# A change to a kernel

A Trainium2 kernel in raw Bass. Each change is traced through the code before it is run; then its result is given, and at the end why.

## The inputs

From the reference program:

~~~python
kernel_name = 'mk_xattn_ffn_d1_seqx_r8_5f9640'
~~~

The reference program's inputs, by name, type and shape:

~~~text
x: float32 [64, 128, 128]
ctx_768: float32 [64, 77, 96]
L0_xattn_W_d2v: float32 [128, 96]
L0_xattn_b_d2v: float32 [128]
L0_xattn_W_img: float32 [128, 128]
L0_xattn_b_img: float32 [128]
L0_xattn_W_txt: float32 [128, 128]
L0_xattn_b_txt: float32 [128]
L0_xattn_W_att0: float32 [64, 128]
L0_xattn_b_att0: float32 [64]
L0_xattn_W_att1: float32 [64, 128]
L0_xattn_b_att1: float32 [64]
L0_xattn_W_f1: float32 [512, 256]
L0_xattn_b_f1: float32 [512]
L0_xattn_W_f2: float32 [128, 512]
L0_xattn_b_f2: float32 [128]
L0_ffn_router_w: float32 [8, 128]
L0_ffn_W1: float32 [8, 128, 512]
L0_ffn_b1: float32 [8, 512]
L0_ffn_W2: float32 [8, 512, 128]
L0_ffn_b2: float32 [8, 128]
~~~

## The kernel

This version passes the check below. Parts that the changes do not touch are left out, as marked.

~~~python
from contextlib import ExitStack
import numpy as np
import concourse.bass as bass
from concourse import mybir
F32 = mybir.dt.float32
BF16 = mybir.dt.bfloat16
I32 = mybir.dt.int32
I16 = mybir.dt.int16
ALU = mybir.AluOpType
ACT = mybir.ActivationFunctionType
AX = mybir.AxisListType.X
P = 128
B = 64
S = 128
E = 128
CT = 77
DC = 96
KV = 64
FF = 512
NC = FF // P
NX = 8
T = B * S
GB = 4
G = B // GB
GT = GB * S
GC = GB * CT
CP = 112
CJ = B * CT // CP
CAP = int(np.ceil(T / NX * 1.25))
NT = T // P + NX
USED = NT - 1
RING = 12
DEPTH = 4
LAG = 10
HS = G // 2
SC = 16
NQ = CJ // 4
QC = 4 * CP
NP = 4
PC = B * CT // NP
XP = 8
OWN = (0, 3, 6)
AG = 5
GR = 4
XW = E + 2
MAGIC = 12582912.0
EPS = 1e-5
LEVELS = 7
HALF = 4 ** LEVELS
HT = 16
FAR = 32768
WIDTHS = (DC, E, E, E, E, NC * 2 * E, FF)
COUNTS = (E * DC, E * E, E * E, KV * E, KV * E, FF * 2 * E, E * FF)
D2V, IMG, TXT, ATT0, ATT1, F1, F2 = range(7)
NSMALL = 7 + NC + 3
Q_CTX, Q_VIS, Q_IMG, Q_X, Q_CAT, Q_H = range(6)
def wait(eng, sem, value):
    if not isinstance(value, int) or value > 0:
        eng.wait_ge(sem, value)
def wait_alone(eng, sem, value, passed):
    if not isinstance(value, int) or value > 0:
        eng.wait_ge(sem, value)
        eng.sem_inc(passed, 1)
def for_loop(eng, start, end, body):
    with eng.Fori(start, end) as i:
        body(i)
class Chain:
    def __init__(self, eng, sem):
        self.eng, self.sem, self.base, self.count = eng, sem, 0, 0
    def link(self, ins):
        ins.then_inc(self.sem, 1)
        self.count += 1
    def join(self):
        self.eng.wait_ge(self.sem, self.base + self.count)
    def loop(self, start, end, per, body):
        first = self.base + self.count
        with self.eng.Fori(start, end) as i:
            self.base, self.count = (i - start) * per + first, 0
            body(i)
            assert self.count == per, self.count
        self.base, self.count = first + (end - start) * per, 0
def xattn_moe(nc, x, ctx_in, weights, biases, router_w, W1, b1, W2, b2, out):
    rows = nc.dram_tensor("token_rows", (T, XW), F32).ap()
    with ExitStack() as stack:
        def sb(name, shape, dtype=F32):
            return stack.enter_context(nc.sbuf_tensor(name, shape, dtype))
        def sem(name):
            return stack.enter_context(nc.semaphore(name))
        psum = stack.enter_context(nc.psum_tensor("psum", [P, 8, 512], F32))
# ... lines 90 to 110 left out
        attT = sb("attT", [P, 2, 2, KV], BF16)
        f1T = sb("f1T", [P, 2, FF], BF16)
        f2T = sb("f2T", [P, NC, E], BF16)
        small_w = sb("small_w", [NX + NX * NC, E])
# ... lines 115 to 146 left out
        def take(n):
            at[0] += n
            return keys[:, at[0] - n:at[0]]
        fused0 = [take(GT) for _ in range(GR)]
        fused1 = [take(GT) for _ in range(GR)]
        kT = [[take(GC) for _ in range(GR)] for _ in range(2)]
        ktok = [[take(GB * P)[0:CT + 1, :] for _ in range(n)] for n in (2, GR)]
        qb_f = qb[:, :].bitcast(F32)
        prob = [[qb_f[:, (2 * l + n) * GC:(2 * l + n + 1) * GC].rearrange("p (b c) -> p b c", b=GB)
                 for n in range(2)] for l in range(2)]
        probT = [sb(f"probT{l}", [CT + 1, GT]) for l in range(2)]
# ... lines 158 to 167 left out
        def route(n):
            return big[:, n * 512:(n + 1) * 512]
# ... lines 170 to 174 left out
        def take_f(n):
            cut[0] += n
            return xqT_f[:, cut[0] - n:cut[0]]
# ... lines 178 to 223 left out
        s_tr = sem("transposed")
        s_trc = sem("transposed_copied")
        s_trd = sem("transposed_copied_vector")
        s_mm = sem("linear_done")
# ... lines 228 to 312 left out
        WOFF = [sum(WIDTHS[:k]) for k in range(7)]
        def wslice(t, k):
            return t[0:KV if k in (ATT0, ATT1) else P, WOFF[k]:WOFF[k] + WIDTHS[k]]
        def bank(n, width=512, rows_=P):
            return psum[0:rows_, n, 0:width]
        def bank_b(n):
            return psum[:, n, :].bitcast(BF16)
        def c4(i):
            return bass.ds(i * GC, GC)
        def g4(i):
            return bass.ds(i * GT, GT)
        def attention_steps(loop, step):
            for t in range(GR - 1):
                step(t, t, t)
            loop(1, G // GR, lambda r: [step(r * GR + (n - 1), (n - 1) % GR, G - 2) for n in range(GR)])
            for t in range(G - 1, G + 3):
                step(t, t % GR, t)
        def hidden_steps(loop, step):
            for t in range(-1, 5):
                step(t, t % 2, t)
            loop(0, (G - 6) // 2, lambda r: [step(r * 2 + (5 + n), (5 + n) % 2, G - 2) for n in range(2)])
            for t in range(G - 1, G + 4):
                step(t, t % 2, t)
# ... lines 336 to 376 left out
        def _(pool):
# ... lines 378 to 391 left out
            for m in (ident, ident_b):
                pool.affine_select(out=m[:, :], in_=m[:, :], compare_op=ALU.not_equal, fill=1.0, base=0,
                                   pattern=[[-1, P]], channel_multiplier=1).then_inc(s_const, 1)
            pool.affine_select(out=not_before_b[:, :], in_=not_before_b[:, :], compare_op=ALU.is_gt, fill=-1.0, base=0,
                               pattern=[[1, P]], channel_multiplier=-1).then_inc(s_const, 1)
            for d in range(-(P // NX) + 1, P // NX):
                pool.affine_select(out=same_expert[:, :], in_=same_expert[:, :], compare_op=ALU.not_equal, fill=1.0,
                                   base=NX * d, pattern=[[-1, P]], channel_multiplier=1).then_inc(s_cc, 1)
                pool.wait_ge(s_cc, 5 + d + P // NX)
# ... lines 401 to 412 left out
            pool.iota(tile_no[:, :], pattern=[[1, NT]], base=0, channel_multiplier=0,
                      allow_small_or_imprecise_dtypes=True).then_inc(s_const, 1)
            pool.iota(tile_no_b[:, :], pattern=[[1, NT]], base=0, channel_multiplier=0,
                      allow_small_or_imprecise_dtypes=True).then_inc(s_const, 1)
            pool.iota(row_no_b[:, :], pattern=[[1, P]], base=0, channel_multiplier=0,
                      allow_small_or_imprecise_dtypes=True).then_inc(s_const, 1)
            pool.iota(part_no[:, :], pattern=[[0, 1]], base=0, channel_multiplier=1,
                      allow_small_or_imprecise_dtypes=True).then_inc(s_const, 1)
            pool.iota(turn_no[:, :], pattern=[[1, B]], base=1, channel_multiplier=0,
                      allow_small_or_imprecise_dtypes=True).then_inc(s_const, 1)
            pool.wait_ge(s_mmc, 2 * NQ + 2)
            v = feat[:, :].rearrange("p (b a c) -> p b a c", b=B, a=CT // 11)
            so_far = qb_f[:, 4 * GC:4 * GC + B * 11].rearrange("p (b c) -> p b c", b=B)
            parts = [v[:, :, a, :] for a in range(CT // 11)] + [so_far[:, :, c] for c in range(1, 11)]
            for n, new in enumerate(parts[1:]):
# ... lines 428 to 432 left out
            def norm(l, i, n):
                pool.wait_ge(s_r[l], i + 1)
                pr = prob[l][n % 2]
                pool.tensor_tensor(pr, pr, arec[:, l, :].unsqueeze(2).to_broadcast([P, GB, CT]), ALU.mult
                                   ).then_inc(s_p[l], 1)
            def residual(i):
                xr = xall[:, bass.ds(i * GB, GB), 0:E]
                pool.tensor_tensor(xr, xr, bf2[:, :].unsqueeze(1).to_broadcast([P, GB, E]), ALU.add).then_inc(s_res, 1)
            def step(t, n, last):
                if last < G:
                    norm(0, t, n)
                if 2 <= last < G + 2:
                    norm(1, t - 2, n + 2)
                if last < G:
                    residual(t)
            pool.wait_ge(s_small, 16 * NSMALL)
# ... lines 449 to 458 left out
            def gather(a):
                n = a % RING
                wait(pool, s_prep, a - RING + 1)
                pool.indirect_dma_start(xg[n], None, rows, bass.IndirectOffsetOnAxis(ap=src_of[:, a:a + 1], axis=0)
                                        ).then_inc(s_g[n], 16)
            def scatter(a):
                n = a % RING
                pool.wait_ge(s_y, a + 1)
                pool.indirect_dma_start(out_rows, bass.IndirectOffsetOnAxis(ap=dst_of[:, a:a + 1], axis=0), y[n], None,
                                        bounds_check=T - 1, oob_is_err=False).then_inc(s_o[n], 16)
# ... lines 469 to 476 left out
        def _(act):
            def linear(src_bank, dst, k, b):
                return act.activation(dst, src_bank, ACT.Identity, bias=bcol[:, b:b + 1], scale=scale[:, k:k + 1])
# ... lines 480 to 484 left out
            def scale_up(dst, src, k, done):
                act.activation(dst, src, ACT.Identity, bias=magic[0:dst.shape[0], :],
                               scale=inv[0:dst.shape[0], k:k + 1]).then_inc(done, 1)
            act.wait_ge(s_const, 15)
            act.activation(warm[:, :], magic[0:1, :], ACT.Identity, scale=0.0)
# ... lines 490 to 497 left out
            act.copy(attT[:, :, :, :], bank_b(0)[:, 3 * P:4 * P].rearrange("p (l k) -> p l k", l=2)
                     .unsqueeze(2).to_broadcast([P, 2, 2, KV])).then_inc(s_wT, 1)
            for k in range(NQ):
                act.wait_ge(s_tr, k + 1)
                act.copy(qa[0:DC, QC * k:QC * k + QC], bank_b(3 + k % 2)[0:DC, 0:QC]).then_inc(s_trc, 1)
            def linears(first, k):
                for n in range(NQ):
                    act.wait_ge(s_mm, first + n + 1)
                    linear(bank(5 + (first + n) % 2, QC), feat[:, QC * n:QC * n + QC], k, k).then_inc(s_mmc, 1)
# ... lines 507 to 509 left out
            act.wait_ge(s_wtr, 2)
            act.copy(f1T[:, :, :], bank_b(1).rearrange("p (h f) -> p h f", h=2)).then_inc(s_wT, 1)
            act.wait_ge(s_wtr, 3)
            act.copy(f2T[:, :, :], bank_b(2)[:, 0:FF].rearrange("p (c d) -> p c d", c=NC)).then_inc(s_wT, 1)
            act.wait_ge(s_wtr, 4)
            act.copy(small_wT[:, :], bank(7, NX + NX * NC)).then_inc(s_wT, 1)
            act.copy(rw_wide[:, P - NX:P], psum[:, 7, 0:NX]).then_inc(s_rw, 1)
            act.wait_ge(s_var, 1)
            act.activation(tmp[:, 3, :], tmp[:, 2, :], ACT.Sqrt).then_inc(s_std, 1)
            def normalise(n):
                act.wait_ge(s_rs0, 2)
                for t in range(n * XP, (n + 1) * XP):
                    m = act.activation(xn[:, t, :], xall[:, t, 0:E], ACT.Identity, bias=tmp[:, 0, t:t + 1],
                                       scale=xall[:, t, E + 1:E + 2])
                m.then_inc(s_xn, 1)
            for n in range(3):
                normalise(n)
            act.wait_ge(s_inv, Q_VIS + 1)
            for n in range(NP):
                scale_up(scaled[:, PC * n:PC * n + PC], feat[:, PC * n:PC * n + PC], Q_VIS, s_fs)
            act.wait_ge(s_sc, 2)
            linears(NQ, IMG)
            for n in range(3, AG):
                normalise(n)
            act.wait_ge(s_inv, Q_IMG + 1)
            for n in range(NP):
                scale_up(scaled[:, PC * n:PC * n + PC], feat[:, PC * n:PC * n + PC], Q_IMG, s_fs)
            def scale_tokens(k, done):
                act.wait_ge(s_inv, k + 1)
                w = T // XP
                for n in range(XP):
                    if n not in OWN:
                        scale_up(big[:, w * n:w * n + w], big[:, w * n:w * n + w], k, done)
            act.activation(warm[:, :], magic[0:1, :], ACT.Exp, scale=0.0)
            scale_tokens(Q_X, s_xs)
            w = T // XP
            for n in range(XP // 2):
                act.wait_ge(s_tr, NQ + n + 1)
                act.copy(xqT[:, w * n:w * n + w], bank_b(n)).then_inc(s_trc, 1)
            act.sem_inc(s_pt[0], 1)
            act.sem_inc(s_pt[1], 1)
            def operands(i, n):
                act.wait_ge(s_fmm, i + 1)
                wait(act, s_up[0], i - (GR - 2))
                linear(bank(0), fused0[n % GR], TXT, TXT).then_inc(s_f, 1)
                for l in range(2):
                    act.wait_ge(s_kmm[l], i + 1)
                    wait(act, s_smm[l], i - (GR - 1))
                    linear(bank(1 + l, GC), kT[l][n % GR], ATT0 + l, ATT0 + l).then_inc(s_k[l], 1)
            def key_tokens(i, n):
                act.wait_ge(s_kt, i + 1)
                for l in range(2):
                    wait(act, s_av[l], i - (GR - 2) if l else i)
                    v = bank(7, GB * P, CT).rearrange("p (b l k) -> p b l k", b=GB, l=2)[:, :, l:l + 1, :]
                    m = act.activation(ktok[l][n % (GR if l else 2)][0:CT, :].rearrange("p (b a k) -> p b a k", b=GB, a=2),
                                       v.to_broadcast([CT, GB, 2, KV]), ACT.Copy,
                                       scale=scale[0:CT, ATT0 + l:ATT0 + l + 1])
                m.then_inc(s_ktc, 1)
            def exp(l, i, n):
                act.wait_ge(s_sub[l], i + 2)
                pr = prob[l][n % 2]
                act.activation(pr, pr, ACT.Exp, scale=float(E) ** -0.5).then_inc(s_e[l], 1)
            def probs_out(l, i):
                act.wait_ge(s_t[l], i + 2)
                act.wait_ge(s_av[l], i + 1)
                act.copy(probT[l][0:CT, :], bank(3 + l, 512, CT)).then_inc(s_pt[l], 1)
            def step(t, n, last):
                if 1 <= last < G + 1:
                    probs_out(0, t - 1)
                if last < G:
                    exp(0, t, n)
                if 3 <= last:
                    probs_out(1, t - 3)
                if 2 <= last < G + 2:
                    exp(1, t - 2, n + 2)
                if last < G - 1:
                    operands(t + 1, n + 1)
                if last < G:
                    key_tokens(t, n)
            act.wait_ge(s_sc, 4)
            act.wait_ge(s_p1, 2)
            operands(0, 0)
            attention_steps(lambda a, b, body: for_loop(act, a, b, body), step)
            scale_tokens(Q_CAT, s_cs)
            with act.Fori(0, G // 2) as r:
                for n in range(2):
                    for pair in range(2):
                        act.wait_ge(s_h, (r * 2 + n) * 2 + (pair + 1))
                        act.copy(hint[pair][:, bass.ds(r * 2 + n, 1), :, :].rearrange("p g c n -> p (g c) n"),
                                 psum[:, 4 * n + 2 * pair:4 * n + 2 * pair + 2, :]).then_inc(s_hcp, 1)
            act.wait_ge(s_sc, 6)
            def relu(h, c):
                products = hint[c // 2][:, 2 * h:2 * h + 2, c % 2, :]
                act.activation(u[h % 2][:, c, :].rearrange("p (g n) -> p g n", g=2), products, ACT.Relu,
                               bias=h_bias[:, c:c + 1], scale=h_scale[:, :]).then_inc(s_relu, 1)
            def sqrt2(k):
                act.wait_ge(s_var2, k + 1)
                act.activation(tmp[:, 3, 0:SC], tmp[:, 2, 0:SC], ACT.Sqrt).then_inc(s_std2, 1)
            def x1T_out(i):
                act.wait_ge(s_x2t, i + 1)
                wait(act, s_lt, i - 1)
                act.copy(xsT[i % 2], bank(2 + i % 2)).then_inc(s_x2c, 1)
            for h in range(-1, HS + 1):
                if h + 1 < HS:
                    wait(act, s_hq, h)
                    relu(h + 1, 0)
                    relu(h + 1, 1)
                if h >= 1:
                    x1T_out(2 * h - 2)
                    if h % 2 == 1 and h >= 3:
                        sqrt2((h - 3) // 2)
                if h + 1 < HS:
                    relu(h + 1, 2)
                    relu(h + 1, 3)
                if h >= 1:
                    x1T_out(2 * h - 1)
            act.wait_ge(s_lt, G)
            act.copy(route(9), bank(4)).then_inc(s_ltc, 1)
            sqrt2(B // SC - 1)
            act.wait_ge(s_d, 1)
            act.activation(route(0), route(0), ACT.Exp).then_inc(s_ex, 1)
            for i in range(B // HT):
                act.wait_ge(s_ht, i + 1)
                act.activation(hot_tile[:, i * HT:(i + 1) * HT, 0, :], hot[:, i * HT:(i + 1) * HT, :], ACT.Copy,
                               scale=part_no[:, :]).then_inc(s_hp, 1)
            def gathered_out(a, n):
                act.wait_ge(s_gt, a + 1)
                wait(act, s_l1, a - (DEPTH - 1))
                act.copy(gT[n % DEPTH], bank(n % 2, P)).then_inc(s_gc, 1)
            def hidden_out(a, n):
                act.wait_ge(s_l1, a + 1)
                wait(act, s_l2, a - (DEPTH - 1))
                for c in range(NC - 1):
                    m = act.activation(hT[n % DEPTH][:, P * c:P * c + P], bank(2 + n % 2)[:, P * c:P * c + P],
                                       ACT.Relu, bias=b1_now[n % DEPTH][:, c:c + 1])
                m.then_inc(s_hc, 1)
            gathered_out(0, 0)
            gathered_out(1, 1)
            for a in range(RING):
                gathered_out(a + 2, a + 2)
                hidden_out(a, a)
            with act.Fori(1, NT // RING - 1) as r:
                for n in range(RING):
                    gathered_out(r * RING + (n + 2), n + 2)
                    hidden_out(r * RING + n, n)
            for a in range(NT - RING, USED):
                if a + 2 < USED:
                    gathered_out(a + 2, a + 2)
                hidden_out(a, a)
        @block.tensor
        def _(pe):
            pe.sem_inc(s_trc, 2)
            pe.sem_inc(s_mmc, 2)
            def spread_max(k):
                pe.wait_ge(s_amax, k + 1)
                pe.transpose(psum[0:1, 7, 0:P], amax[:, k:k + 1], ident[:, :]).then_inc(s_grow, 1)
                pe.wait_ge(s_gm, k + 1)
                pe.matmul(psum[:, 7, P + k:P + k + 1], ones[0:1, :], gmax[0:1, k:k + 1],
                          start=True, stop=True).then_inc(s_gcol, 1)
            pe.wait_ge(s_const, 15)
            spread_max(Q_CTX)
            pe.wait_ge(s_wsum, 7)
            pe.matmul(bank(6, 7), ones[:, :], wsum[:, :], start=True, stop=True).then_inc(s_wtot, 1)
            pe.wait_ge(s_wq, 5)
            for k in (D2V, IMG, TXT):
                pe.transpose(bank_b(0)[0:WIDTHS[k], P * k:P * k + P], wslice(wq, k), ident_b[:, :])
            pe.transpose(bank_b(0)[:, 3 * P:3 * P + KV], wslice(wq, ATT0), ident_b[0:KV, 0:KV])
            pe.transpose(bank_b(0)[:, 3 * P + KV:4 * P], wslice(wq, ATT1), ident_b[0:KV, 0:KV]).then_inc(s_wtr, 1)
            cq = ctx_q.rearrange("p (j d) -> p j d", j=CJ)
            for k in range(NQ):
                pe.wait_ge(s_trc, k + 1)
                pe.wait_ge(s_cq, (4 * k + 3) * NP // CJ + 1)
                for j in range(4):
                    m = pe.transpose(bank_b(3 + k % 2)[0:DC, CP * j:CP * j + CP], cq[:, 4 * k + j, :],
                                     ident_b[0:CP, 0:CP])
                m.then_inc(s_tr, 1)
            pe.wait_ge(s_wq, 7)
            f1q = wslice(wq, F1).rearrange("p (c h i) -> p c h i", c=NC, h=2)
            for c in range(NC):
                for h in range(2):
                    m = pe.transpose(bank_b(1)[:, h * FF + c * P:h * FF + c * P + P], f1q[:, c, h, :], ident_b[:, :])
            m.then_inc(s_wtr, 1)
            f2q = wslice(wq, F2).rearrange("p (c i) -> p c i", c=NC)
            for c in range(NC):
                m = pe.transpose(bank_b(2)[:, c * P:c * P + P], f2q[:, c, :], ident_b[:, :])
            m.then_inc(s_wtr, 1)
            pe.wait_ge(s_small, 16 * NSMALL)
            pe.wait_ge(s_inv, Q_CTX + 1)
            pe.wait_ge(s_rwm, 1)
            pe.transpose(bank(7, NX + NX * NC), small_w[:, :], ident[0:NX + NX * NC, 0:NX + NX * NC]).then_inc(s_wtr, 1)
            def linears(first, w, src, pieces=None):
                for n in range(NQ):
                    pe.wait_ge(s_mmc, first + n + 1)
                    if pieces is not None:
                        pe.wait_ge(pieces, (QC * n + QC - 1) // PC + 1)
                    pe.matmul(bank(5 + (first + n) % 2, QC), w, src[:, QC * n:QC * n + QC],
                              start=True, stop=True).then_inc(s_mm, 1)
            pe.wait_ge(s_wT, 3)
            pe.wait_ge(s_trc, NQ + 2)
            linears(0, wT[0:DC, 0:P], qa[0:DC, :])
            pe.wait_ge(s_wT, 6)
            pe.wait_ge(s_rw, 1)
            spread_max(Q_VIS)
            linears(NQ, wT[:, P:2 * P], qb, s_vq)
            spread_max(Q_IMG)
            spread_max(Q_X)
            pe.wait_ge(s_trc, NQ + 2)
            pe.wait_ge(s_mmc, 2 * NQ + 2)
            w = T // XP
            for n in range(XP):
                pe.wait_ge(s_xq, n + 1)
                for j in range(B // XP):
                    m = pe.transpose(bank_b(n)[:, P * j:P * j + P], tok_b[:, w * n + P * j:w * n + P * j + P],
                                     ident_b[:, :])
                m.then_inc(s_tr, 1)
            for l in range(2):
                pe.sem_inc(s_av[l], 1)
                pe.sem_inc(s_t[l], 1)
            def project(i):
                wait(pe, s_f, i)
                pe.matmul(bank(0), wT[:, 2 * P:3 * P], xqT[:, g4(i)], start=True, stop=True).then_inc(s_fmm, 1)
            def keys_product(l, i):
                wait(pe, s_sub[l], i + 1 if l == 0 else i - 1)
                wait(pe, s_k[l], i)
                pe.matmul(bank(1 + l, GC), attT[:, l, :, :].rearrange("p a k -> p (a k)"), qa[:, c4(i)],
                          start=True, stop=True).then_inc(s_kmm[l], 1)
            def key_tokens_product(i, n):
                wait(pe, s_ktc, i)
                for b in range(GB):
                    m = pe.matmul(bank(7, GB * P, CT)[:, P * b:P * b + P].rearrange("p (l k) -> p l k", l=2),
                                  qa[:, bass.ds(i * GC + CT * b, CT)], attT[:, :, 0, :], start=True, stop=True)
                m.then_inc(s_kt, 1)
            def scores(l, i, n, keys_read):
                pe.wait_ge(s_f if l == 0 else s_up[0], i + 1 + l)
                pe.wait_ge(s_k[l], keys_read)
                src = fused1 if l else fused0
                for b in range(GB):
                    m = pe.matmul(bank(1 + l)[:, CT * b:CT * b + CT], src[n % GR][:, P * b:P * b + P],
                                  kT[l][n % GR][:, CT * b:CT * b + CT], start=True, stop=True)
                m.then_inc(s_smm[l], 1)
            def turn(l, i, n):
                pe.wait_ge(s_p[l], i + 1)
                pe.wait_ge(s_pt[l], i + 1)
                for b in range(GB):
                    m = pe.transpose(bank(3 + l, 512, CT)[:, P * b:P * b + P], prob[l][n % 2][:, b, :], ident[:, :])
                m.then_inc(s_t[l], 1)
            def attend(l, i, n):
                pe.wait_ge(s_pt[l], i + 2)
                pe.wait_ge(s_ktc, i + 1)
                pe.wait_ge(s_up[l], i + 1)
                for b in range(GB):
                    m = pe.matmul(bank(5 + l)[:, P * b:P * b + P],
                                  ktok[l][n % (GR if l else 2)][:, P * b:P * b + P],
                                  probT[l][:, P * b:P * b + P], start=True, stop=True)
                m.then_inc(s_av[l], 1)
            def step(t, n, last):
                if last < G:
                    scores(0, t, n, t + 1)
                if 2 <= last < G + 2:
                    scores(1, t - 2, n + 2, t + 1 if last < G else G)
                if 1 <= last < G + 1:
                    turn(0, t - 1, n + 1)
                if 3 <= last:
                    turn(1, t - 3, n + 1)
                if last < G - 1:
                    project(t + 1)
                    keys_product(0, t + 1)
                if 1 <= last < G + 1:
                    attend(0, t - 1, n - 1)
                if last < G - 1:
                    keys_product(1, t + 1)
                if 3 <= last:
                    attend(1, t - 3, n - 3)
                if last < G:
                    key_tokens_product(t, n)
            pe.wait_ge(s_trd, XP // 2)
            pe.wait_ge(s_trc, NQ + 2 + XP // 2)
            pe.wait_ge(s_iq, NP)
            pe.wait_ge(s_p1, 2)
            pe.wait_ge(s_ktb, 16 * (2 + GR))
            keys_product(0, 0)
            keys_product(1, 0)
            project(0)
            attention_steps(lambda a, b, body: for_loop(pe, a, b, body), step)
            spread_max(Q_CAT)
            def hidden(i, c, b):
                pe.matmul(bank(b), f1T[:, 0, P * c:P * c + P], tok_b[:, g4(i)], start=True, stop=False)
                return pe.matmul(bank(b).rearrange("p (b s) -> p b s", b=GB), f1T[:, 1, P * c:P * c + P],
                                 avg_q[:, bass.ds(i * GB, GB)].unsqueeze(2).to_broadcast([P, GB, S]),
                                 start=False, stop=True)
            pe.sem_inc(s_hcp, 4)
            def hidden_chunks(i, n, r):
                if n == 0:
                    pe.wait_ge(s_catq, r + 2)
                for pair in range(2):
                    pe.wait_ge(s_hcp, i * 2 + (pair + 1))
                    hidden(i, 2 * pair, 4 * n + 2 * pair)
                    hidden(i, 2 * pair + 1, 4 * n + 2 * pair + 1).then_inc(s_h, 1)
            with pe.Fori(0, G // 2) as r:
                for n in range(2):
                    hidden_chunks(r * 2 + n, n, r)
            spread_max(Q_H)
            def out_product(i):
                pe.wait_ge(s_hq, i // 2 + 1)
                wait(pe, s_x1, i - 1)
                for b in range(GB):
                    at = (i % 2) * GT + P * b
                    for c in range(NC):
                        m = pe.matmul(bank(i % 2)[:, P * b:P * b + P], hq[i // 2 % 2][:, c, at:at + P], f2T[:, c, :],
                                      start=(c == 0), stop=(c == NC - 1))
                m.then_inc(s_f2, 1)
            def turn_x1(i):
                pe.wait_ge(s_x1, i + 1)
                wait(pe, s_x2c, i - 1)
                for b in range(GB):
                    m = pe.transpose(bank(2 + i % 2)[:, P * b:P * b + P], xall[:, i * GB + b, 0:E], ident[:, :])
                m.then_inc(s_x2t, 1)
            def logits(i):
                pe.wait_ge(s_x2c, i + 1)
                pe.matmul(bank(4), rw_wide[:, P - NX - NX * i:2 * P - NX - NX * i], xsT[i % 2], start=i == 0,
                          stop=i == G - 1).then_inc(s_lt, 1)
            pe.wait_ge(s_rw, 1)
            for i in range(G + 2):
                if i < G:
                    out_product(i)
                if 1 <= i <= G:
                    turn_x1(i - 1)
                if i >= 2:
                    logits(i - 2)
            pe.wait_ge(s_ltc, 1)
            for b in range(GB):
                m = pe.transpose(bank(5)[:, P * b:P * b + P], route(9)[:, P * b:P * b + P], ident[:, :])
            m.then_inc(s_lg, 1)
            pe.wait_ge(s_v, 1)
            for n in range(4):
                m = pe.transpose(bank(0)[:, P * n:P * n + P], route(2)[:, P * n:P * n + P], ident[:, :])
            m.then_inc(s_vt, 1)
            with pe.Fori(0, 2 * LEVELS) as k:
                pe.wait_ge(s_cnt, k + 1)
                pe.matmul(bank(1, 3), same_expert[:, :], cnt[:, :], start=True, stop=True).then_inc(s_cnt2, 1)
            pe.wait_ge(s_thr, 1)
            pe.transpose(psum[0:1, 2, 0:P], thr[:, :], ident[:, :]).then_inc(s_thr_r, 1)
            pe.wait_ge(s_thr_c, 1)
            pe.matmul(bank(3, NX), ones[0:1, :], t64[0][0:1, 0:NX], start=True, stop=True).then_inc(s_thr_s, 1)
            above, ties, final = (tok_b[:, n * 512:(n + 1) * 512] for n in range(3))
            pe.wait_ge(s_ms, 1)
            pe.matmul(bank(4), ones_b[:, :], above, start=True, stop=True)
            pe.matmul(bank(5), ones_b[:, :], ties, start=True, stop=True)
            pe.matmul(bank(6), not_before_b[:, :], ties, start=True, stop=True).then_inc(s_ps, 1)
            pe.wait_ge(s_ms, 2)
            pe.matmul(bank(0), ones_b[:, :], final, start=True, stop=True)
            pe.matmul(bank(1), not_before_b[:, :], final, start=True, stop=True).then_inc(s_ps, 1)
            def place(i):
                pe.wait_ge(s_hr, i + 1)
                pe.wait_ge(s_hp, i + 1)
                pe.wait_ge(s_hu, i + 1)
                rows_, tiles = hot_row[:, i * HT:(i + 1) * HT, :], hot_tile[:, i * HT:(i + 1) * HT, :, :]
                for t in range(HT):
                    m = pe.matmul(bank(2, 2 * NT), rows_[:, t, :], tiles[:, t, :, :].rearrange("p a c -> p (a c)"),
                                  start=i == 0 and t == 0, stop=i == B // HT - 1 and t == HT - 1)
                m.then_inc(s_inv_mm, 1)
            for i in range(B // HT):
                place(i)
            pe.wait_ge(s_idx, 3)
            pe.wait_ge(s_moe, 16 * 10)
            def turn_rows(a, n):
                pe.wait_ge(s_prep, a + 1)
                wait(pe, s_gc, a - 1)
                pe.transpose(bank(n % 2, P), gn[n % DEPTH], ident[:, :]).then_inc(s_gt, 1)
            def layer1(a, n):
                pe.wait_ge(s_gc, a + 1)
                wait(pe, s_hc, a - 1)
                wait(pe, s_hd, a - 1)
                for c in range(NC):
                    dst = bank(2 + n % 2)[:, P * c:P * c + P] if c < NC - 1 else bank(6 + n % 2, P)
                    m = pe.matmul(dst, w1_now[n % DEPTH][:, P * c:P * c + P], gT[n % DEPTH], start=True, stop=True)
                m.then_inc(s_l1, 1)
            def layer2(a, n):
                e = pe.value_load(expert_of[0:1, bass.ds(a, 1)], min_val=0, max_val=NX - 1)
                pe.wait_ge(s_hc, a + 1)
                pe.wait_ge(s_hd, a + 1)
                wait(pe, s_y, a - 1)
                for c in range(NC):
                    m = pe.matmul(bank(4 + n % 2, E), hT[n % DEPTH][:, P * c:P * c + P],
                                  w2s[:, bass.ds(e, 1), c, :].rearrange("p e d -> p (e d)"),
                                  start=(c == 0), stop=(c == NC - 1))
                m.then_inc(s_l2, 1)
            turn_rows(0, 0)
            turn_rows(1, 1)
            for a in range(RING):
                turn_rows(a + 2, a + 2)
                layer1(a, a)
                if a >= 2:
                    layer2(a - 2, a - 2)
            with pe.Fori(1, NT // RING - 1) as r:
                for n in range(RING):
                    turn_rows(r * RING + (n + 2), n + 2)
                    layer1(r * RING + n, n)
                    layer2(r * RING + (n - 2), n - 2)
            for a in range(NT - RING, USED + 2):
                if a + 2 < USED:
                    turn_rows(a + 2, a + 2)
                if a < USED:
                    layer1(a, a)
                layer2(a - 2, a - 2)
        @block.vector
        def _(dve):
            ch = Chain(dve, s_dve)
            def do(ins):
                ch.link(ins)
                ch.join()
            def global_scale(k, uses, meanwhile=(None, None)):
                if meanwhile[0]:
                    meanwhile[0]()
                dve.wait_ge(s_grow, k + 1)
                dve.tensor_reduce(gmax[0:1, k:k + 1], psum[0:1, 7, 0:P], AX, ALU.max).then_inc(s_gm, 1)
                if meanwhile[1]:
                    meanwhile[1]()
                dve.wait_ge(s_gcol, k + 1)
                do(dve.tensor_scalar(iscale[:, k:k + 1], psum[:, 7, P + k:P + k + 1], 1e-8, 1.0 / 127.0,
                                     ALU.max, ALU.mult))
                dve.reciprocal(inv[:, k:k + 1], iscale[:, k:k + 1]).then_inc(s_inv, 1)
                for w in uses:
                    ins = dve.tensor_tensor(scale[:, w:w + 1], ws[:, w:w + 1], iscale[:, k:k + 1], ALU.mult)
                    if w == uses[-1]:
                        ins.then_inc(s_sc, 1)
            def layer_norm_steps(st, mean, n, ready, count, done):
                me, m2e, mo, m2o = (st[:, :, j] for j in (1, 2, 4, 5))
                a, b_, v = tmp[:, 0, 0:n], tmp[:, 1, 0:n], tmp[:, 2, 0:n]
                def sums():
                    dve.wait_ge(ready, count)
                    ch.link(dve.tensor_tensor(a, me, mo, ALU.add))
                    ch.link(dve.tensor_tensor(b_, me, mo, ALU.subtract))
                    ch.link(dve.tensor_tensor(v, m2e, m2o, ALU.add))
                def square():
                    ch.join()
                    dve.tensor_scalar(mean, a, 0.5, None, ALU.mult).then_inc(s_mean, 1)
                    ch.link(dve.tensor_tensor(b_, b_, b_, ALU.mult))
                def combine():
                    ch.join()
                    ch.link(dve.scalar_tensor_tensor(v, b_, float(E) / 4, v, ALU.mult, ALU.add))
                def finish():
                    ch.join()
                    dve.tensor_scalar(v, v, 1.0 / E, EPS, ALU.mult, ALU.add).then_inc(done, 1)
                return sums, square, combine, finish
            w = CJ * DC // NP
            dve.wait_ge(s_const, 13)
            for n in range(NP):
                dve.wait_ge(s_ctx[n], 16)
                ch.link(dve.tensor_reduce(part[0:CP, 0, n:n + 1], ctx_raw[0:CP, w * n:w * n + w], AX, ALU.max,
                                          apply_absolute_value=True))
            ch.join()
            dve.tensor_reduce(amax[0:CP, Q_CTX:Q_CTX + 1], part[0:CP, 0, 0:NP], AX, ALU.max).then_inc(s_amax, 1)
            def weight_sums(which):
                dve.wait_ge(s_w, 16 * 7)
                for k in which:
                    rows_ = KV if k in (ATT0, ATT1) else P
                    dve.tensor_reduce(wsum[0:rows_, k:k + 1], wslice(wraw, k), AX, ALU.add,
                                      apply_absolute_value=True).then_inc(s_wsum, 1)
            def ctx_magic_off(n):
                dve.wait_ge(s_fs, n + 1)
                dve.tensor_scalar(ctx_q[:, w * n:w * n + w], ctx_raw[0:CP, w * n:w * n + w], MAGIC, None, ALU.subtract
                                  ).then_inc(s_cq, 1)
            global_scale(Q_CTX, [], (None, lambda: weight_sums(range(F1))))
            weight_sums((F1, F2))
            ctx_magic_off(0)
            dve.wait_ge(s_wtot, 1)
            do(dve.tensor_tensor(ws[:, :], bank(6, 7), inv_counts[:, :], ALU.mult))
            do(dve.tensor_scalar(ws[:, :], ws[:, :], 1e-5, None, ALU.max))
            dve.tensor_tensor(scale[:, D2V:D2V + 1], ws[:, D2V:D2V + 1], iscale[:, Q_CTX:Q_CTX + 1], ALU.mult
                              ).then_inc(s_sc, 1)
            ch.link(dve.tensor_scalar(wlim[:, 0, :], ws[:, :], 0.5, None, ALU.mult))
            do(dve.tensor_scalar(wlim[:, 1, :], ws[:, :], -0.5, None, ALU.mult))
            def ternary(which):
                for k in which:
                    rows_ = KV if k in (ATT0, ATT1) else P
                    ch.link(dve.tensor_scalar(wslice(wneg, k), wslice(wraw, k), wlim[0:rows_, 1, k:k + 1], None,
                                              ALU.is_lt))
                ch.join()
                for k in which:
                    rows_ = KV if k in (ATT0, ATT1) else P
                    dve.scalar_tensor_tensor(wslice(wq, k), wslice(wraw, k), wlim[0:rows_, 0, k:k + 1], wslice(wneg, k),
                                             ALU.is_gt, ALU.subtract).then_inc(s_wq, 1)
            ternary(range(F1))
            for n in range(1, NP):
                ctx_magic_off(n)
            ternary((F1, F2))
            dve.wait_ge(s_small, 16 * NSMALL)
            do(dve.tensor_reduce(rw_mean[:, 0:1], small_w[0:NX, :], AX, ALU.add))
            do(dve.tensor_scalar(rw_mean[:, 1:2], rw_mean[:, 0:1], 1.0 / E, None, ALU.mult))
            dve.tensor_scalar(small_w[0:NX, :], small_w[0:NX, :], rw_mean[:, 1:2], None, ALU.subtract).then_inc(s_rwm, 1)
            for n in range(XP):
                dve.wait_ge(s_x[n], 16)
                for t in range(B // XP * n, B // XP * (n + 1)):
                    m = dve.bn_stats(stats[:, t, :], xall[:, t, 0:E])
            m.then_inc(s_bn0, 1)
            for small in layer_norm_steps(stats[:, :, :], xall[:, :, E], B, s_bn0, 1, s_var):
                small()
            def less_mean(n):
                t = slice(n * 2 * GB, (n + 1) * 2 * GB)
                ch.link(dve.tensor_tensor(xn[:, t, :], xall[:, t, 0:E], xall[:, t, E:E + 1].to_broadcast([P, 2 * GB, E]),
                                          ALU.subtract))
            def over_deviation(n):
                t = slice(n * 2 * GB, (n + 1) * 2 * GB)
                ch.link(dve.tensor_tensor(xn[:, t, :], xn[:, t, :],
                                          xall[:, t, E + 1:E + 2].to_broadcast([P, 2 * GB, E]), ALU.mult))
            def maxima(first, pieces=range(NP)):
                for n in pieces:
                    dve.wait_ge(s_mmc, first + 2 + -(-PC * (n + 1) // QC))
                    ch.link(dve.tensor_reduce(part[:, 0, n:n + 1], feat[:, PC * n:PC * n + PC], AX, ALU.max,
                                              apply_absolute_value=True))
                ch.join()
            def take_magic_off(dst, first, done, meanwhile=()):
                for n in range(NP):
                    if n < len(meanwhile):
                        meanwhile[n]()
                    dve.wait_ge(s_fs, first + n + 1)
                    dve.tensor_scalar(dst[:, PC * n:PC * n + PC], scaled[:, PC * n:PC * n + PC], MAGIC, None,
                                      ALU.subtract).then_inc(done, 1)
# ... lines 1029 to 1042 left out
            def ln_max(n, lo, hi):
                ch.link(dve.tensor_reduce(part[:, 1, n:n + 1], big[:, lo * T // XP:hi * T // XP], AX, ALU.max,
                                          apply_absolute_value=True))
            ln_max(0, AG, XP)
            maxima(NQ)
            dve.tensor_reduce(amax[:, Q_IMG:Q_IMG + 1], part[:, 0, 0:NP], AX, ALU.max).then_inc(s_amax, 1)
            dve.wait_ge(s_xn, 3)
# ... lines 1050 to 1056 left out
            def quantise_tokens(k, scaled_, done):
                w, waits = T // XP, 0
                for n in range(XP):
                    v = big[:, w * n:w * n + w]
                    if n in OWN:
                        dve.wait_ge(s_inv, k + 1)
                        do(dve.tensor_scalar(v, v, inv[:, k:k + 1], MAGIC, ALU.mult, ALU.add))
                    else:
                        waits += 1
                        dve.wait_ge(scaled_, waits)
                    dve.tensor_scalar(tok_b[:, w * n:w * n + w], v, MAGIC, None, ALU.subtract).then_inc(done, 1)
            quantise_tokens(Q_X, s_xs, s_xq)
            w = T // XP
            for n in range(XP // 2, XP):
                dve.wait_ge(s_tr, NQ + n + 1)
                dve.tensor_copy(xqT[:, w * n:w * n + w], bank_b(n)).then_inc(s_trd, 1)
            for l in range(2):
                dve.sem_inc(s_sub[l], 1)
                dve.sem_inc(s_up[l], 1)
            def scores_in(l):
                return bank(1 + l, GC).rearrange("p (b c) -> p b c", b=GB)
            def maximum(l, i):
                dve.wait_ge(s_smm[l], i + 1)
                dve.tensor_reduce(amx[:, l, :], scores_in(l), AX, ALU.max).then_inc(s_mx[l], 1)
            def less_max(l, i, n):
                dve.wait_ge(s_mx[l], i + 1)
                wait(dve, s_t[l], i)
                dve.tensor_tensor(prob[l][n % 2], scores_in(l), amx[:, l, :].unsqueeze(2).to_broadcast([P, GB, CT]),
                                  ALU.subtract).then_inc(s_sub[l], 1)
            def total(l, i, n):
                dve.wait_ge(s_e[l], i + 1)
                dve.tensor_reduce(asum[:, l, :], prob[l][n % 2], AX, ALU.add).then_inc(s_sum[l], 1)
            def invert(l, i):
                dve.wait_ge(s_sum[l], i + 1)
                wait(dve, s_p[l], i)
                dve.reciprocal(arec[:, l, :], asum[:, l, :]).then_inc(s_r[l], 1)
            def update(l, i, n):
                dve.wait_ge(s_av[l], i + 2)
                dst, src = (big[:, g4(i)], fused1[n % GR]) if l else (fused1[n % GR], fused0[n % GR])
                dve.scalar_tensor_tensor(dst, bank(5 + l), 0.1, src, ALU.mult, ALU.add).then_inc(s_up[l], 1)
            def maximum_fused(i):
                dve.wait_ge(s_up[1], i + 2)
                dve.tensor_reduce(part[:, 2, bass.ds(i, 1)], big[:, g4(i)], AX, ALU.max,
                                  apply_absolute_value=True).then_inc(s_fm, 1)
            def step(t, n, last):
                first, second = last < G, 2 <= last < G + 2
                if first:
                    maximum(0, t)
                if second:
                    maximum(1, t - 2)
                if first:
                    less_max(0, t, n)
                if second:
                    less_max(1, t - 2, n + 2)
                if first:
                    total(0, t, n)
                if second:
                    total(1, t - 2, n + 2)
                if first:
                    invert(0, t)
                if second:
                    invert(1, t - 2)
                if 1 <= last < G + 1:
                    update(0, t - 1, n - 1)
                if 3 <= last:
                    update(1, t - 3, n - 3)
                    maximum_fused(t - 3)
            attention_steps(lambda a, b, body: for_loop(dve, a, b, body), step)
            dve.wait_ge(s_avg, CT // 11 - 1 + 10)
            do(dve.tensor_scalar(avg[:, :], avg[:, :], 1.0 / CT, None, ALU.mult))
            ch.link(dve.tensor_reduce(part[:, 3, 0:1], avg[:, :], AX, ALU.max, apply_absolute_value=True))
            dve.wait_ge(s_fm, G)
            ch.join()
# ... lines 1130 to 1161 left out
            def quantise_hidden(h):
                dve.wait_ge(s_relu, (h + 1) * NC)
                wait(dve, s_f2, 2 * h - 2)
                dve.tensor_scalar(hq[h % 2], u[h % 2], MAGIC, MAGIC, ALU.add, ALU.subtract).then_inc(s_hq, 1)
            def x1(i):
                xr = xall[:, i * GB:(i + 1) * GB, 0:E]
                dve.wait_ge(s_f2, i + 1)
                dve.scalar_tensor_tensor(xr, bank(i % 2).rearrange("p (b d) -> p b d", b=GB), scale[:, F2:F2 + 1],
                                         xr, ALU.mult, ALU.add).then_inc(s_x1, 1)
            small = []
            def half_statistics(i):
                dve.wait_ge(s_x1, i + 1)
                for b in range(GB):
                    if small:
                        small.pop(0)()
                    m = dve.bn_stats(stats[:, i * GB + b, :], xall[:, i * GB + b, 0:E])
                m.then_inc(s_bn, 1)
            def statistics(k):
                t = slice(k * SC, (k + 1) * SC)
                return layer_norm_steps(stats[:, t, :], xall[:, t, E], SC, s_bn, (k + 1) * (SC // GB), s_var2)
            def inverse_deviation(k):
                dve.wait_ge(s_std2, k + 1)
                dve.wait_ge(s_mean, k + 2)
                dve.reciprocal(xall[:, k * SC:(k + 1) * SC, E + 1], tmp[:, 3, 0:SC]).then_inc(s_rs, 1)
# ... lines 1186 to 1201 left out
            def v3(ap):
                return ap.rearrange("p (t e) -> p t e", e=NX)
            def over_e(ap):
                return ap.unsqueeze(2).to_broadcast([P, B, NX])
            def over_t(ap):
                return ap.unsqueeze(1).to_broadcast([P, B, NX])
            def by_group(ap):
                return ap.rearrange("p (g b) -> p g b", b=GB)
# ... lines 1210 to 1248 left out
            def search(n):
                ch.link(dve.memset(thr[:, :], 0.0))
                do(dve.tensor_copy(cand[:, :], steps[:, 0, 3:6]))
                level(0, n * LEVELS + 1)
                ch.loop(0, (LEVELS - 1) // 3, 4 * 3,
                        lambda r: [level(r * 3 + k, r * 3 + (k + n * LEVELS + 1)) for k in (1, 2, 3)])
                do(dve.tensor_scalar(half[:, n:n + 1], thr[:, :], 1.0 / HALF, None, ALU.mult))
# ... lines 1256 to 1266 left out
            def et(ap):
                return ap.rearrange("p (e t) -> p t e", e=NX)
            ch.link(dve.tensor_tensor(et(above), v3(route(2)), over_t(thr8[:, :]), ALU.is_gt))
            do(dve.tensor_tensor(v3(route(0)), v3(route(2)), over_t(thr8[:, :]), ALU.is_equal))
            dve.tensor_tensor(et(ties), v3(route(0)), v3(route(1)), ALU.mult).then_inc(s_ms, 1)
            def earlier(columns, rows_, full):
                do(dve.tensor_tensor_scan(full, seg[:, :], columns, 0.0, ALU.mult, ALU.add))
                do(dve.tensor_tensor(v3(route(7)), et(full), et(rows_), ALU.add))
            dve.wait_ge(s_ps, 1)
# ... lines 1276 to 1305 left out
            def one_hots(i):
                t = slice(i * HT, (i + 1) * HT)
                dve.tensor_tensor(hot[:, t, :], tile_no_b[:, :].unsqueeze(1).to_broadcast([P, HT, NT]),
                                  t64[4][:, t].unsqueeze(2).to_broadcast([P, HT, NT]), ALU.is_equal).then_inc(s_ht, 1)
                dve.tensor_tensor(hot_row[:, t, :], row_no_b[:, :].unsqueeze(1).to_broadcast([P, HT, P]),
                                  t64[5][:, t].unsqueeze(2).to_broadcast([P, HT, P]), ALU.is_equal).then_inc(s_hr, 1)
# ... lines 1312 to 1342 left out
            def hidden_out(a, n):
                dve.wait_ge(s_l1, a + 1)
                wait(dve, s_l2, a - (DEPTH - 1))
                c = NC - 1
                dve.tensor_scalar(hT[n % DEPTH][:, P * c:P * c + P], bank(6 + n % 2, P),
                                  b1_now[n % DEPTH][:, c:c + 1], 0.0, ALU.add, ALU.max).then_inc(s_hd, 1)
            def result(a, n):
                dve.wait_ge(s_l2, a + 1)
                dve.tensor_tensor(y[n % RING], bank(4 + n % 2, E), y[n % RING], ALU.add).then_inc(s_y, 1)
# ... lines 1352 to 1358 left out
            def body(r):
                for n in range(RING):
                    prepare(r * RING + (n + 3), n + 3, (r + ((n + 3) // RING + 1)) * 16)
                    hidden_out(r * RING + n, n)
                    result(r * RING + (n - 2), n - 2)
# ... lines 1364 to 1370 left out
_WEIGHTS = ["d2v", "img", "txt", "att0", "att1", "f1", "f2"]
def kernel(**inputs):
# ... lines 1373 to 1376 left out
    def given(name):
        a = np.ascontiguousarray(inputs[name])
        arrays[f"in_{name}"] = a
        return nc.dram_tensor(f"in_{name}", a.shape, mybir.dt.from_np(a.dtype), kind="ExternalInput").ap()
# ... lines 1381 to 1383 left out
    out = nc.dram_tensor("out_0", (B, S, E), F32, kind="ExternalOutput").ap()
# ... lines 1385 to 1388 left out
~~~

## The check

Each version is built for the chip and then run in the instruction-level simulator with its race detector on. The run must end, and the outputs must be finite and agree with the reference within bounds. A version can fail by a data race, a semaphore race, a deadlock, NaN or inf, wrong values, a read of memory that it has not written, or a refusal by the build. The simulator fills memory that was never written with NaN and refuses most reads of bytes that still belong to an earlier tile.

## Change 1, to the kernel above

~~~diff
--- before.py
+++ after.py
@@ -711,8 +711,12 @@
             pe.wait_ge(s_rw, 1)
             spread_max(Q_VIS)
             linears(NQ, wT[:, P:2 * P], qb, s_vq)
+            def keep_busy(n, columns):
+                for _ in range(n):
+                    pe.matmul(columns, f1T[:, 0, 0:P], f1T[:, 0, 0:columns.shape[-1]], start=True, stop=True)
             spread_max(Q_IMG)
             spread_max(Q_X)
+            keep_busy(4, bank(3))
             pe.wait_ge(s_trc, NQ + 2)
             pe.wait_ge(s_mmc, 2 * NQ + 2)
             w = T // XP
@@ -722,6 +726,8 @@
                     m = pe.transpose(bank_b(n)[:, P * j:P * j + P], tok_b[:, w * n + P * j:w * n + P * j + P],
                                      ident_b[:, :])
                 m.then_inc(s_tr, 1)
+            pe.wait_ge(s_trc, NQ + 2 + 1)
+            keep_busy(4, bank(0))
             for l in range(2):
                 pe.sem_inc(s_av[l], 1)
                 pe.sem_inc(s_t[l], 1)
@@ -739,6 +745,8 @@
                     m = pe.matmul(bank(7, GB * P, CT)[:, P * b:P * b + P].rearrange("p (l k) -> p l k", l=2),
                                   qa[:, bass.ds(i * GC + CT * b, CT)], attT[:, :, 0, :], start=True, stop=True)
                 m.then_inc(s_kt, 1)
+            def fill(n):
+                keep_busy(n, bank(1)[:, GC + 4:512])
             def scores(l, i, n, keys_read):
                 pe.wait_ge(s_f if l == 0 else s_up[0], i + 1 + l)
                 pe.wait_ge(s_k[l], keys_read)
@@ -763,17 +771,25 @@
                                   probT[l][:, P * b:P * b + P], start=True, stop=True)
                 m.then_inc(s_av[l], 1)
             def step(t, n, last):
+                if last < GR - 1:
+                    fill(6)
                 if last < G:
                     scores(0, t, n, t + 1)
                 if 2 <= last < G + 2:
                     scores(1, t - 2, n + 2, t + 1 if last < G else G)
+                if 1 <= last < GR - 1:
+                    fill(6)
                 if 1 <= last < G + 1:
                     turn(0, t - 1, n + 1)
                 if 3 <= last:
                     turn(1, t - 3, n + 1)
+                if last < GR - 1:
+                    fill(4)
                 if last < G - 1:
                     project(t + 1)
                     keys_product(0, t + 1)
+                if 1 <= last < GR - 1:
+                    fill(4)
                 if 1 <= last < G + 1:
                     attend(0, t - 1, n - 1)
                 if last < G - 1:
@@ -790,8 +806,11 @@
             keys_product(0, 0)
             keys_product(1, 0)
             project(0)
+            fill(6)
             attention_steps(lambda a, b, body: for_loop(pe, a, b, body), step)
+            keep_busy(5, bank(0))
             spread_max(Q_CAT)
+            keep_busy(10, bank(0))
             def hidden(i, c, b):
                 pe.matmul(bank(b), f1T[:, 0, P * c:P * c + P], tok_b[:, g4(i)], start=True, stop=False)
                 return pe.matmul(bank(b).rearrange("p (b s) -> p b s", b=GB), f1T[:, 1, P * c:P * c + P],
@@ -809,6 +828,7 @@
                 for n in range(2):
                     hidden_chunks(r * 2 + n, n, r)
             spread_max(Q_H)
+            keep_busy(17, bank(0))
             def out_product(i):
                 pe.wait_ge(s_hq, i // 2 + 1)
                 wait(pe, s_x1, i - 1)
~~~

### Trace

1. The hunks, in order.
- H1: defines `keep_busy`, matmuls of `f1T[:, 0, 0:P]` against `f1T[:, 0, 0:columns.shape[-1]]` with `start=True, stop=True` and no semaphore. It adds 4 of them into `bank(3)` after `spread_max(Q_X)`.
- H2: adds `pe.wait_ge(s_trc, NQ + 2 + 1)` and 4 matmuls into `bank(0)` after the token transposes.
- H3: defines `fill`, whose target is `bank(1)[:, GC + 4:512]`.
- H4: calls `fill` in `step` when `last < GR - 1`, so for t = 0, 1, 2.
- H5: adds `fill(6)` after `project(0)`, and 5 and 10 matmuls into `bank(0)` around `spread_max(Q_CAT)`.
- H6: adds 17 matmuls into `bank(0)` after `spread_max(Q_H)`.

2. Constants. GC = 4·77 = 308. CJ = 64·77/112 = 44, so NQ = 11. G = 16, GR = 4, XP = 8. The fill columns are 312..511, 200 fp32 values, on all 128 partitions of bank 1.

3. Operands. `f1T` is bf16 [128, 2, 512] in SBUF. The stationary operand is 128×128. The moving operand is 512 or 200 wide, the output is fp32 in one bank, and all of this is legal. Is `f1T` written before the first read? ACT's increments of `s_wT` come in queue order, and the last three printed are the `f1T`, `f2T` and `small_wT` copies. PE runs `pe.wait_ge(s_wT, 6)` before the second `linears`, ahead of every `keep_busy`. The operands hold data.

4. H1, bank 3. The earlier readers are the ACT copies `act.copy(qa[...], bank_b(3 + k % 2)...)`, 11 increments of `s_trc` on top of the 2 from `pe.sem_inc(s_trc, 2)`. PE already passed `pe.wait_ge(s_trc, NQ + 2)` (13) before `linears(0, ...)`, so those reads are complete. The next write is the transpose into `bank_b(3)` at n = 3. It follows on PE and covers all 8·128 bf16 columns. Matmuls complete in program order, so the garbage is overwritten before `s_tr` rises.

5. H2, bank 0. The ACT copy of `bank_b(0)` at n = 0 is increment number 14 = NQ + 3, which is what the new wait asks for. That copy needs `s_tr >= 12`, given by PE's n = 0 transposes issued earlier, and ACT's `scale_tokens(Q_X, s_xs)` does not depend on anything later on PE. No cycle forms. ACT is the only engine incrementing `s_trc` after the start, so 14 names that copy. The remaining copies read banks 1..7. `project(0)` later overwrites bank 0 with `start=True`. This hunk is ordered.

6. H5, first fill. PE's order is `keys_product(0, 0)`, `keys_product(1, 0)`, `project(0)`, `fill(6)`.
- `keys_product(0, 0)` writes `bank(1, GC)`, columns 0..307, and increments `s_kmm[0]` to 1.
- ACT `operands(0, 0)` waits `s_fmm >= 1`, reads bank 0, waits `s_kmm[0] >= 1`, then runs `linear(bank(1 + l, GC), kT[l]...)`. That reads bank 1, columns 0..307, all partitions, and increments `s_k[0]`.
- `fill(6)` has no wait of its own. The first PE wait on `s_k[0]` is `pe.wait_ge(s_k[l], keys_read)` inside `scores(0, 0, 0, 1)`.
- That wait comes after this `fill(6)` and after the `fill(6)` at the head of `step(0)`.

Is anything left to order the 12 fill writes against ACT's read of bank 1? The waits before them (`s_trd`, `s_trc`, `s_iq`, `s_p1`, `s_ktb`, `s_sub[0] >= 1`) all precede `keys_product(0, 0)`. ACT does not wait on the fills either: its waits on `s_fmm` and `s_kmm[0]` are met by matmuls issued before them. The two accesses are unordered.

7. Do the disjoint columns, 312..511 against 0..307, make this safe? The Trainium skill, page "PSUM — Partial Sum Buffer", states that two engines on one bank × 32-partition quadrant at once raise `PSUM_COLLISION`. It states this also when they touch disjoint columns of the bank, and its rule is to guard by bank × quadrant, not by address. Both accesses cover all four quadrants of bank 1. This is a bank conflict with no semaphore between the two sides.

8. H4, step t = 0. After `scores(0, 0, ...)` writes bank 1 and raises `s_smm[0]` to 1, DVE reads the bank twice:
- `maximum(0, 0)` reads `scores_in(0)` = `bank(1, GC)`.
- `less_max(0, 0, 0)` reads it again and raises `s_sub[0]` to 2.

PE next issues `fill(4)` at once, before `project(1)` and `keys_product(0, 1)`. The wait `wait(pe, s_sub[l], i + 1 ...)`, here `s_sub[0] >= 2`, sits inside `keys_product(0, 1)`, after the fill. So `fill(4)` writes bank 1 immediately behind the scores matmuls, when DVE has just been released to read it. This is a second conflict, and overlap in time is likely.

9. Steps t = 1 and 2.
- The opening `fill(6)` precedes the wait `s_k[0] >= t + 1`, while ACT reads the keys of `keys_product(0, t)` from bank 1.
- The `fill(6)` after scores meets DVE's `maximum(0, t)`.
- The `fill(4)` after `keys_product(0, t + 1)` meets ACT's `operands(t + 1)` read.

The loop passes `last = G - 2 = 14` and the tail steps pass 15..18, so no fill is issued there.

10. Values, leaving collisions aside. A `start=True` matmul clears the written-bits of the bank, not the data. Every matmul into bank 1 in this phase is a single one with `start=True, stop=True`, so no accumulation group is broken. Nobody reads columns 312..511 in this phase. The arithmetic is untouched.

11. H5, bank 0 after attention. The last ACT read of bank 0 is `operands(15)`, which raises `s_f` to 16. `scores(0, 15, ...)` waits `s_f >= 16`, so both `keep_busy` runs follow it. `spread_max(Q_CAT)` uses bank 7 only. `hidden` then starts bank 0 with `start=True`. No reader is exposed.

12. H6, bank 0 after the hidden loop. The last use of banks 0–1 is r = 7, n = 0, pair 0 (i = 14). Its ACT copy is copy 29, which brings `s_hcp` to 4 + 29 = 33. PE's largest wait is i = 15, pair 1: `s_hcp >= 32`, one short. The order therefore has to come through `spread_max(Q_H)`'s wait on `s_amax`. The DVE lines that raise it for Q_H are left out, so this hunk stays undecided. It comes later in the run in any case.

13. Weighing. The build should accept the operands, and no added wait forms a cycle (step 5). The fills in bank 1 are unordered against ACT and DVE reads of the same bank × quadrants on every schedule, first at the `fill(6)` after `project(0)` against ACT's `linear(bank(1, GC), kT[0][0], ...)`. The case for a pass is that the bytes are disjoint. The check counts a PSUM bank conflict as a race, so the forecast is a data race at the start of the attention phase.

Verdict before the run: it fails with a data race (chance of passing: 14 in 100).

### Result

The version failed with a data race.

~~~text
PsumBankConflict: PSUM bank conflict (core 0): Activation READ(psum) and the earlier PE WRITE(psum) both use PSUM bank 1, partitions 0-31, and nothing orders them: the earlier instruction is PE instruction #180 and engine Activation is only synchronized with PE instructions through #168.
Prior Instruction I-2123 :  PE Matmult out=[dt.float32@psum_set+824:[[4096, 128], [1, 200]]] in=[dt.bfloat16@f1T_set:[[1024, 128], [1, 200]], dt.bfloat16@f1T_set:[[1024, 128], [1, 128]]] start_tensor_calc=True stop_tensor_calc=True tile_size=(128, 128) tile_position=(0, 0) 
Current Instruction I-1175 : ACT Activation wait:S[keys_product0]>=1 out=[dt.float32@keys_set+4096:[[9856, 128], [1, 308]]] in=[dt.float32@psum_set+512:[[4096, 128], [1, 308]], dt.float32@bcol_set+3:[[9, 128], [1, 1]], dt.float32@scale_set+3:[[7, 128], [1, 1]], 0] func=ActivationFunctionType.Identity  update:S[keys_ready0]++1
~~~

## Trying a fix

Steps 6 to 9 found this: PE #180, I-2123 at `psum_set+824`, is a `fill` in bank 1; I-1175 is ACT's `operands(0, 0)` read at `psum_set+512`. Every `fill` needs a bank without readers; bank 6 has none until `attend(1, 0)`, which one target line supplies.

~~~diff
--- before.py
+++ after.py
@@ -747,5 +747,5 @@
                 m.then_inc(s_kt, 1)
             def fill(n):
-                keep_busy(n, bank(1)[:, GC + 4:512])
+                keep_busy(n, bank(6)[:, GC + 4:512])
             def scores(l, i, n, keys_read):
                 pe.wait_ge(s_f if l == 0 else s_up[0], i + 1 + l)
~~~

Before the first `fill`, PE waits `s_trd >= 4`, so DVE's copy of bank 6 is complete. All fills end with t = 2, and `attend(1, 0)` at t = 3 precedes DVE's next read through `s_av[1] >= 2`. Counts and widths stay the same. The remaining risk is the 17 matmuls into bank 0 after `spread_max(Q_H)`: their order against ACT's copy 29 likely comes through left-out DVE waits. Chance of passing: 91 in 100.

The patched version passed the check.

The run confirms that the fills pass in bank 6; it was not run on a chip. The patch cures the fault: no other engine touches that bank while they run, and no wait is added. It gives up no part of the change. Waits on `s_k[0]` and `s_sub[0]` before the fills could guard bank 1 instead, but would hold back the filler. The forecast's remark on `spread_max(Q_H)` guesses at left-out lines, and the 17 matmuls after it were not tested alone.

## Why change 1 failed

Two engines must be ordered per bank × quadrant, even on disjoint columns, by the Trainium skill, "PSUM — Partial Sum Buffer". Before the change, PE's `s_k[0]` wait in `scores` and its `s_sub[0]` wait in `keys_product` guarded bank 1.

A chip would be harmed whenever the two accesses overlap: that page gives status 1004 and mostly wrong data for the colliding reader (not run on a chip).

The trace in hindsight. The forecast before the run of change 1 was right. Steps 6 and 7 decided it and hold: they named the unordered pair, counted the 12 fills and applied the bank × quadrant rule.

Step 3 rested partly on left-out lines, since the first `s_wT` increments are not all printed. Step 12 left `keep_busy(17, bank(0))` open on left-out DVE lines. The patched version keeps it and the check accepted it, so the detector found these matmuls ordered after ACT's copy 29; the lines that order them are not printed. The further conflicts of steps 8 and 9 were not reported (not run separately); the patched version lacks them, because its fills leave bank 1.

To carry over. When filler matmuls are added to keep PE busy, check their target by PSUM bank × quadrant, not by column. Every ACT or DVE access to the same bank × quadrant must be ordered before or after the filler by semaphores.
